# A change to a kernel

A Trainium2 kernel in raw Bass. Each change is traced through the code before it is run; then its result is given, and at the end why.

## The inputs

The reference program's inputs, by name, type and shape:

~~~text
x: float32 [3125, 32]
src: int32 [100000]
dst: int32 [100000]
edge_attr_4: float32 [100000, 4]
L0_gnn_W1: float32 [64, 64]
L0_gnn_b1: float32 [64]
L0_gnn_W2: float32 [64, 128]
L0_gnn_b2: float32 [128]
L0_gnn_W3: float32 [128, 64]
L0_gnn_b3: float32 [64]
L0_gnn_W4: float32 [64, 32]
L0_gnn_b4: float32 [32]
L2_gnn_weight: float32 [32, 32]
L2_gnn_bias: float32 [32]
L3_gnn_Wl1: float32 [32, 256]
L3_gnn_Wr1: float32 [32, 256]
L3_gnn_att1: float32 [8, 32]
L3_gnn_b1: float32 [32]
L3_gnn_g1: float32 [32]
L3_gnn_be1: float32 [32]
L3_gnn_Wl2: float32 [32, 256]
L3_gnn_Wr2: float32 [32, 256]
L3_gnn_att2: float32 [8, 32]
L3_gnn_b2: float32 [32]
L3_gnn_g2: float32 [32]
L3_gnn_be2: float32 [32]
L3_gnn_Wl3: float32 [32, 256]
L3_gnn_Wr3: float32 [32, 256]
L3_gnn_att3: float32 [8, 32]
L3_gnn_b3: float32 [32]
L3_gnn_g3: float32 [32]
L3_gnn_be3: float32 [32]
~~~

## The kernel

This version passes the check below. Parts that the changes do not touch are left out, as marked.

~~~python
from contextlib import ExitStack
import numpy as np
import concourse.bass as bass
from concourse import mybir
ALU = mybir.AluOpType
ACT = mybir.ActivationFunctionType
AX = mybir.AxisListType
F32 = mybir.dt.float32
BF16 = mybir.dt.bfloat16
I32 = mybir.dt.int32
P = 128
N = 3125
C = 32
E = 100000
W = -(-N // P)
LAST = N - (W - 1) * P
BLOCK = 256
BLOCKS = -(-E // BLOCK)
STEPS = -(-(BLOCKS + W - 1) // 8) * 8
SLOTS = 2 * STEPS
G = SLOTS // 8
HALF = G // 2
ROWS = 4
NO_NODE = 8191
HID = 64
H = 8
HC = H * C
LAYERS = 3
JB = 16
SG = SLOTS // JB
BIG = 1e30
EPS = 1e-5
TAB = C + 3 * C // 2
ZC = HC + H
DVE_SLOTS = 3
NT = -(-(W * P) // 512)
YT = -(-2 * W // 4)
assert G % 2 == 0 and SLOTS % JB == 0 and SG % 4 == 0
def build(nc, x, edge_blocks, L0, W_gcn, b_gcn, gat, out):
    with ExitStack() as ctx:
        def sb(name, shape, dt=F32):
            return ctx.enter_context(nc.sbuf_tensor(name, shape, dt))
        def sem(name):
            return ctx.enter_context(nc.semaphore(name))
        ps = ctx.enter_context(nc.psum_tensor("ps", [P, 8, 512], F32))
        table = nc.dram_tensor("table", [W * P, TAB], F32).ap()
        turned_dram = nc.dram_tensor("turned_dram", [G, P, 8 * P], BF16).ap()
        xs_dram = nc.dram_tensor("xs_dram", [G, P, 8 * C], F32).ap()
        X = sb("X", [P, W, C])
        T1 = sb("T1", [P, W, C])
        T2 = sb("T2", [P, W, C])
        nodecol = sb("nodecol", [P, 12, W])
        acc = sb("acc", [P, W, 272])
        src = sb("src", [P, SLOTS + 16])
        dloc = sb("dloc", [P, SLOTS])
        gone = sb("gone", [P, SLOTS])
        last = sb("last", [P, SLOTS], BF16)
        logit = sb("logit", [P, SLOTS, H])
# ... lines 59 to 64 left out
        rows = sb("rows", [P, 2, 8, TAB])
        xs = sb("xs", [P, 2, 8, C])
        lin = sb("lin", [P, 2, 8, H])
        hot = sb("hot", [P, 2, 8, P])
# ... lines 69 to 73 left out
        iota = sb("iota", [P, P])
# ... lines 75 to 100 left out
        block_no = sb("block_no", [P, 4], I32)
        win = sb("win", [P, 16, W + 1])
        win_i = sb("win_i", [P, 2, W + 1], I32)
        anyreset = sb("anyreset", [P, 2])
        resetrow = sb("resetrow", [1, 2, P])
        powers = [nodecol[:, 2, :], nodecol[:, 4, :], nodecol[:, 2, :], nodecol[:, 7, :], nodecol[:, 2, :]] \
            + [bn[:, 1, :]] * LAYERS + [nodecol[:, 2, :]]
        hotf = hot[:, :, :, :].rearrange("p b j n -> p (b j n)")
        selfcol = hotf[:, 0:4 * W * H].rearrange("p (k w h) -> p k w h", k=4, w=W)
        rest = hotf[:, 4 * W * H:4 * W * H + W * C].rearrange("p (w c) -> p w c", w=W)
        tabf = hotf[:, 0:W * TAB]
        tab = tabf.rearrange("p (w c) -> p w c", w=W)
        tabparts = tabf.bitcast(BF16).rearrange("p (w c) -> p w c", w=W)
        accf = acc[:, :, :].rearrange("p w c -> p (w c)")
        dst_i = accf[:, 0:1024].bitcast(I32)
        dst_all = accf[:, 1024:2048]
        junk = accf[:, 2048:3072]
        step_no = accf[:, 3072:3072 + STEPS + 4]
        step_win = accf[:, 3500:3500 + STEPS + 4]
        step_blk = accf[:, 3930:3930 + STEPS + 4]
        step_tmp = accf[:, 4360:4360 + STEPS + 4]
        spreads = [t.rearrange("p (g j h) -> p g j h", g=SG, j=JB)
                   for t in (logit[:, :, :].rearrange("p s h -> p (s h)"), accf[:, 0:SLOTS * H])]
        staged = hotf[:, 0:1024].rearrange("p (k c) -> p k c", k=2)
        o1 = order1[:, :, :].rearrange("p a b -> p (a b)")
# ... lines 126 to 128 left out
        blocks_f = o2[:, 0:4 * 1024].rearrange("p (g r) -> p g r", g=4)
        dstf = hot[:, 0, :, :].rearrange("p j n -> p (j n)")[:, 0:SLOTS]
        prevf = hot[:, 1, :, :].rearrange("p j n -> p (j n)")[:, 0:SLOTS]
        nodeslots = o1[:, 4 * 1024:4 * 1024 + 2 * SLOTS].rearrange("p (k s) -> p k s", k=2)
# ... lines 133 to 146 left out
        px = [o1[:, k * 2176:(k + 1) * 2176].rearrange("p (j c) -> p j c", j=8) for k in range(2)]
# ... lines 148 to 161 left out
        blocks_in = sem("blocks_in")
        blocks_floated = sem("blocks_floated")
        slots_turned = sem("slots_turned")
        slots_copied = sem("slots_copied")
        flags_spread = sem("flags_spread")
        flags_turned = sem("flags_turned")
        flags_copied = sem("flags_copied")
        table_ready = sem("table_ready")
        table_stored = sem("table_stored")
        begun = sem("begun")
        idx_ready = sem("idx_ready")
        gathered = [sem(f"gathered{b}") for b in range(2)]
        hot_made, hotb_made = sem("hot_made"), sem("hotb_made")
        px_made_pool = sem("px_made_pool")
        hot_turned = sem("hot_turned")
        turned_made = sem("turned_made")
        turned_stored = [sem(f"turned_stored{b}") for b in range(2)]
        turned_in = [sem(f"turned_in{b}") for b in range(2)]
        xwin_in = [sem(f"xwin_in{b}") for b in range(2)]
        xd_summed = sem("xd_summed")
        xs_copied = sem("xs_copied")
        lin_copied, prod_made, prod_summed = sem("lin_copied"), sem("prod_made"), sem("prod_summed")
        x_turned = sem("x_turned")
        xT_copied = sem("xT_copied")
        h1_summed, h1_made = sem("h1_summed"), sem("h1_made")
        h2_summed, h2_made = sem("h2_summed"), sem("h2_made")
        h3_summed, h3_made = sem("h3_summed"), sem("h3_made")
        agg_summed = sem("agg_summed")
        acc_added = sem("acc_added")
        srchot_made, degree_summed = sem("srchot_made"), sem("degree_summed")
        z_summed, logit_made = sem("z_summed"), sem("logit_made")
        xs_stored = [sem(f"xs_stored{b}") for b in range(2)]
        xs_in = [sem(f"xs_in{b}") for b in range(2)]
        px_made, p_made = sem("px_made"), sem("p_made")
        root_asked, root_done = sem("root_asked"), sem("root_done")
        order_staged = sem("order_staged")
        order_turned, order_copied = sem("order_turned"), sem("order_copied")
        back_asked, back_turned, back_copied = sem("back_asked"), sem("back_turned"), sem("back_copied")
        carry_asked, carry_turned = sem("carry_asked"), sem("carry_turned")
        small_asked, small_turned, small_copied = sem("small_asked"), sem("small_turned"), sem("small_copied")
        small_summed = sem("small_summed")
        zn_summed, zn_read = sem("zn_summed"), sem("zn_read")
        y_asked, y_turned, y_copied, y_summed = sem("y_asked"), sem("y_turned"), sem("y_copied"), sem("y_summed")
        bn_asked, bn_summed = sem("bn_asked"), sem("bn_summed")
        h3_biased, linked = sem("h3_biased"), sem("linked")
        out_stored = sem("out_stored")
        block = ctx.enter_context(nc.Block())
        def pipelined(eng, both, front, back):
            front(0, 0)
            with eng.Fori(0, HALF - 1) as i:
                both((i, 1), (i, 0))
                both((i + 1, 0), (i, 1))
            both((HALF - 1, 1), (HALF - 1, 0))
            back(HALF - 1, 1)
        def pipelined_by_three(eng, steps):
            end = HALF - 1
            steps((0, 0), None, None, None)
# ... lines 219 to 228 left out
        def pool_gathers(pool, pas):
            def group(i, b):
                done = pas * G + 2 * i + b
                pool.wait_ge(table_stored, 16 * (pas + 1))
                pool.wait_ge(idx_ready, done + 1)
                if pas == 0:
                    pool.wait_ge(x_turned, 2 * i + b + 1)
                elif pas < 3:
                    pool.wait_ge(agg_summed, done - 1)
                else:
                    pool.wait_ge(x_turned, (pas - 2) * G + 2 * i + b + 1)
                    pool.wait_ge(xs_copied, (pas - 3) * G + 2 * i + b + 1)
                pool.sem_inc(begun, 1)
                for j in range(8):
                    pool.indirect_dma_start(
                        rows[:, b, j, :], None, table,
                        bass.IndirectOffsetOnAxis(ap=idx[:, b, j:j + 1], axis=0)).then_inc(gathered[b], 16)
            with pool.Fori(0, HALF) as i:
                group(i, 0)
                group(i, 1)
        def weigh(eng, i, b, lo, hi):
            return eng.tensor_tensor(
                px[b][:, lo:hi, 0:HC].rearrange("p j (h c) -> p j h c", h=H),
                logit[:, bass.ds(16 * i + 8 * b + lo, hi - lo), :].unsqueeze(3).broadcast_to([P, hi - lo, H, C]),
                xs[:, b, lo:hi, :].unsqueeze(2).broadcast_to([P, hi - lo, H, C]), ALU.mult)
        def pool_weighs(pool, l):
            pool.wait_ge(weighed, l + 1)
            def group(i, b):
                pool.wait_ge(agg_summed, (3 + l) * G + 2 * i + b - 1)
                pool.wait_ge(xs_in[b], 16 * (l * HALF + i + 1))
                weigh(pool, i, b, DVE_SLOTS, 8).then_inc(px_made_pool, 1)
            with pool.Fori(0, HALF) as i:
                group(i, 0)
                group(i, 1)
        @block.gpsimd
        def _(pool):
            pool.iota(iota[:, :], [[1, P]], 0, 0, allow_small_or_imprecise_dtypes=True).then_inc(consts_made, 1)
            pool.memset(ones[:, :], 1.0).then_inc(consts_made, 1)
            pool.wait_ge(consts_made, 2)
            pool.affine_select(ident[:, :], ones[:, :], [[-1, P]], ALU.is_equal, 0.0, 0, 1).then_inc(consts_made, 1)
            pool.iota(step_no[:, 0:STEPS], [[1, STEPS]], 0, 0, allow_small_or_imprecise_dtypes=True).then_inc(consts_made, 1)
            pool.iota(step_no[:, STEPS:STEPS + 4], [[P, 4]], 0, 1, allow_small_or_imprecise_dtypes=True
                      ).then_inc(consts_made, 1)
            pool.iota(lastmask[:, :], [[0, 1]], 0, 1, allow_small_or_imprecise_dtypes=True).then_inc(consts_made, 1)
            pool.wait_ge(steps_made, 1)
            for g in range(4):
                pool.indirect_dma_start(
                    blocks_i[:, g, :], None, edge_blocks,
                    bass.IndirectOffsetOnAxis(ap=block_no[:, g:g + 1], axis=0)).then_inc(blocks_in, 16)
            pool_gathers(pool, 0)
            pool_gathers(pool, 1)
            pool_gathers(pool, 2)
            for l in range(LAYERS):
                pool_gathers(pool, 3 + l)
                pool_weighs(pool, l)
        def window_of(eng, code, k):
            return nc.s_assert_within(eng.snap((code >> (5 * k)) & 31), 0, W - 1,
                                      skip_runtime_bounds_check_because="DVE clamps the windows that it packs")
        def load_windows(sp, which, i, b):
            done = which * G + 2 * i + b
            sp.wait_ge(xd_summed, done + 1)
            code = sp.value_load(packed[0:1, bass.ds(2 * i + b, 1)], min_val=0, max_val=(1 << 20) - 1)
            for k in range(4):
                w = window_of(sp, code, k)
                sp.dma_start(xwin[:, b, k, :], table[bass.ds(w * P, P), C:TAB].bitcast(BF16)
                             ).then_inc(xwin_in[b], 16)
        def sp_pass0(sp):
            sp.wait_ge(table_stored, 16)
            def front(i, b):
                load_windows(sp, 0, i, b)
            def back(i, b):
                sp.wait_ge(turned_made, 2 * i + b + 1)
                sp.dma_start(turned_dram[bass.ds(2 * i + b, 1), :, :].rearrange("a p c -> (a p) c"),
                             turned[:, b, :]).then_inc(turned_stored[b], 16)
            pipelined(sp, lambda f, k: (front(*f), back(*k)), front, back)
            for b in range(2):
                sp.wait_ge(turned_stored[b], 16 * (HALF + 1))
        def sp_gather_side(sp, l):
            sp.wait_ge(table_stored, 16 * (l + 4))
            def front(i, b):
                load_windows(sp, l + 1, i, b)
                sp.dma_start(turned[:, b, :], turned_dram[bass.ds(2 * i + b, 1), :, :].rearrange("a p c -> (a p) c")
                             ).then_inc(turned_in[b], 16)
            def back(i, b):
                sp.wait_ge(xs_copied, l * G + 2 * i + b + 3)
                sp.dma_start(xs_dram[bass.ds(2 * i + b, 1), :, :].rearrange("a p c -> (a p) c"),
                             xs[:, b, :, :].rearrange("p j c -> p (j c)")).then_inc(xs_stored[b], 16)
            pipelined(sp, lambda f, k: (front(*f), back(*k)), front, back)
            for b in range(2):
                sp.wait_ge(xs_stored[b], 16 * ((l + 1) * HALF + 1))
        def sp_sum_side(sp, l):
            sp.wait_ge(x_turned, (l + 2) * G + 2)
            def group(i, b):
                sp.wait_ge(px_made, l * G + 2 * i + b + 1)
                sp.wait_ge(px_made_pool, l * G + 2 * i + b + 1)
                sp.dma_start(xs[:, b, :, :].rearrange("p j c -> p (j c)"),
                             xs_dram[bass.ds(2 * i + b, 1), :, :].rearrange("a p c -> (a p) c")
                             ).then_inc(xs_in[b], 16)
            with sp.Fori(0, HALF) as i:
                group(i, 0)
                group(i, 1)
        def store_table(sp, n):
            sp.wait_ge(table_ready, n + 1)
            sp.dma_start(table.rearrange("(w p) c -> p w c", p=P), tab[:, :, :]).then_inc(table_stored, 16)
        @block.sync
        def _(sp):
            full = BLOCKS // P
            sp.dma_start(dst_i[:, 0:full * BLOCK].rearrange("p (g r) -> p g r", g=full),
                         edge_blocks[0:full * P, BLOCK:2 * BLOCK].rearrange("(p g) r -> p g r", g=full)
                         ).then_inc(edges_in, 16)
            sp.wait_ge(x_zeroed, 2)
            sp.dma_start(dst_i[0:BLOCKS - full * P, full * BLOCK:(full + 1) * BLOCK],
                         edge_blocks[full * P:BLOCKS, BLOCK:2 * BLOCK]).then_inc(edges_in, 16)
            sp.dma_start(X[:, 0:W - 1, :], x[0:(W - 1) * P, :].rearrange("(w p) c -> p w c", p=P)).then_inc(x_in, 16)
            sp.dma_start(X[0:LAST, W - 1, :], x[(W - 1) * P:N, :]).then_inc(x_in, 16)
            store_table(sp, 0)
            sp_pass0(sp)
            store_table(sp, 1)
            store_table(sp, 2)
            for l in range(LAYERS):
                store_table(sp, 3 + l)
                sp_gather_side(sp, l)
                sp_sum_side(sp, l)
            sp.wait_ge(table_ready, 4 + LAYERS)
            sp.dma_start(out[0:(W - 1) * P, :].rearrange("(w p) c -> p w c", p=P), X[:, 0:W - 1, :]).then_inc(out_stored, 16)
            sp.dma_start(out[(W - 1) * P:N, :], X[0:LAST, W - 1, :]).then_inc(out_stored, 16)
            sp.wait_ge(out_stored, 32)
# ... lines 356 to 374 left out
            def front(i, b):
                g = 2 * i + b
                act.wait_ge(hot_turned, g + 1)
                act.wait_ge(turned_stored[b], 16 * (i + 1))
                act.activation(turned[:, b, :], ps[:, 0:2, :].rearrange("p k c -> p (k c)"), ACT.Copy
                               ).then_inc(turned_made, 1)
            def front2(i, b):
                act.wait_ge(x_turned, 2 * i + b + 3)
                act.activation(xT[:, b, :], ps[:, 3, :], ACT.Copy).then_inc(xT_copied, 1)
            def back(i, b):
                g = 2 * i + b
                act.wait_ge(h1_summed, g + 1)
                act.activation(h1, ps[:, 4, :], ACT.Relu, bias=bcol[:, 0:1]).then_inc(h1_made, 1)
            def back2(i, b):
                g = 2 * i + b
                act.wait_ge(h2_summed, g + 1)
                act.activation(h2, ps[:, 5:7, :].rearrange("p k c -> p (k c)"), ACT.Relu, bias=bcol[:, 1:2]
                               ).then_inc(h2_made, 1)
            def steps(ahead, f, k, behind):
                if k:
                    back(*k)
                    back2(*k)
                if f:
                    front2(*f)
                if ahead:
                    front(*ahead)
            pipelined_by_three(act, steps)
        def pair(b, k):
            n = 2 + 2 * ((4 * b + k) % 3)
            return ps[:, n:n + 2, :]
        def act_gather_side(act, l):
            base = (l + 1) * G
            def front(i, b):
                g = 2 * i + b
                act.wait_ge(gathered[b], 128 * ((3 + l) * HALF + i + 1))
                act.wait_ge(xs_stored[b], 16 * (l * HALF + i + 1))
                act.activation(xs[:, b, :, :], rows[:, b, :, 0:C], ACT.Copy).then_inc(xs_copied, 1)
                act.wait_ge(x_turned, base + g + 3)
                act.activation(xT[:, b, :], ps[:, b, :], ACT.Copy).then_inc(xT_copied, 1)
            def back(i, b):
                for k in range(4):
                    act.wait_ge(z_summed, l * 4 * G + 8 * i + 4 * b + k + 1)
                    act.activation(lin[:, b, 2 * k:2 * k + 2, :], pair(b, k)[:, :, HC:ZC], ACT.Copy
                                   ).then_inc(lin_copied, 1)
            def both(f, k):
                back(*k)
                front(*f)
            pipelined(act, both, front, back)
        def act_sum_side(act, l):
            act.wait_ge(back_copied, (l + 1) * SG // 4)
            act.activation(logit[:, :, :], logit[:, :, :], ACT.Exp).then_inc(weighed, 1)
            act.wait_ge(weighed, l + 1)
            def group(i, b):
                act.wait_ge(agg_summed, (3 + l) * G + 2 * i + b - 1)
                sl = bass.ds(16 * i + 8 * b, 8)
                act.activation(px[b][:, :, HC:HC + H], logit[:, sl, :], ACT.Copy).then_inc(p_made, 1)
                act.activation(px[b][:, :, HC + H:HC + 2 * H], endmax[:, sl, :], ACT.Copy).then_inc(p_made, 1)
            with act.Fori(0, HALF) as i:
                group(i, 0)
                group(i, 1)
        def act_small(act, n, rows_):
            act.wait_ge(small_turned, n + 1)
            for k in range(NT):
                c = min(512, W * P - 512 * k)
                act.activation(nodeT[0:rows_, 512 * k:512 * k + c], ps[0:rows_, k, 0:c], ACT.Copy
                               ).then_inc(small_copied, 1)
        def act_root(act, n):
            act.wait_ge(root_asked, n + 1)
            act.activation(root[:, 0:powers[n].shape[1]], powers[n], ACT.Sqrt).then_inc(root_done, 1)
        @block.scalar
        def _(act):
            act.wait_ge(weights_zeroed, 2 + LAYERS)
            for dst, srcw in weights:
                act.dma_start(dst, srcw).then_inc(weights_in, 16)
            for n in range(2 * SG // 4):
                act.wait_ge(flags_turned, n + 1)
                tile = (newF, newR)[n // (SG // 4)]
                k = n % (SG // 4)
                act.activation(tile[:, 4 * k:4 * k + 4, :].rearrange("p g e -> p (g e)"), ps[:, n % 8, :], ACT.Copy
                               ).then_inc(flags_copied, 1)
            act_pass0(act)
            act_small(act, 0, HID)
            for n in range(4):
                act_root(act, n)
            act_small(act, 1, C)
            act_root(act, 4)
            for l in range(LAYERS):
                act_small(act, 2 + l, C)
                act_gather_side(act, l)
                act.wait_ge(logit_made, (l + 1) * G)
                view = logit[:, :, :].rearrange("p (j g) h -> p g j h", j=JB)
                def stage_order(n):
                    for k in range(4):
                        ins = act.activation(staged[:, n % 2, k * P:(k + 1) * P].rearrange("p (j h) -> p j h", h=H),
                                             view[:, 4 * n + k, :, :], ACT.Copy)
                    ins.then_inc(order_staged, 1)
                stage_order(0)
                stage_order(1)
                for n in range(SG // 4):
                    act.wait_ge(order_turned, l * (SG // 4) + n + 1)
                    if n + 2 < SG // 4:
                        stage_order(n + 2)
                    act.activation(order1[:, 4 * n:4 * n + 4, :].rearrange("p g e -> p (g e)"), ps[:, n % 4, :],
                                   ACT.Copy).then_inc(order_copied, 1)
                act_sum_side(act, l)
                act.wait_ge(exp_asked, l + 1)
                act.activation(selfcol[:, 0:2, :, :], selfcol[:, 0:2, :, :], ACT.Exp).then_inc(exp_done, 1)
                for n in range(YT):
                    c = min(4, 2 * W - 4 * n) * P
                    act.wait_ge(y_turned, l * YT + n + 1)
                    act.activation(yT[:, 512 * n:512 * n + c], ps[:, 1 + n % 6, 0:c], ACT.Copy).then_inc(y_copied, 1)
                act_root(act, 5 + l)
            act_root(act, 5 + LAYERS)
        def pe_dst_rows(pe, b, bank):
            for j in range(8):
                q = 64 * (j % 2) + C
                for s in range(3):
                    mm = pe.matmul(ps[q:q + C, bank, (j // 2) * P:(j // 2 + 1) * P],
                                   xwin[:, b, j // 2, s * C:(s + 1) * C], turned[:, b, j * P:(j + 1) * P],
                                   start=(s == 0), stop=(s == 2))
            mm.then_inc(xd_summed, 1)
        def pe_src_rows(pe, b, bank):
            for j in range(8):
                q = 64 * (j % 2)
                for s in range(3):
                    mm = pe.matmul(ps[q:q + C, bank, (j // 2) * P:(j // 2 + 1) * P],
                                   rowparts[b][:, j, 2 * C + s * C:2 * C + (s + 1) * C], identb[:, :],
                                   start=(s == 0), stop=(s == 2))
            mm.then_inc(x_turned, 1)
        def pe_pass0(pe):
            def front_a(i, b):
                pe.wait_ge(hotb_made, 2 * i + b + 1)
                for j in range(8):
                    mm = pe.matmul(ps[:, j // 4, (j % 4) * P:(j % 4 + 1) * P], hotb[:, b, j, :], identb[:, :],
                                   start=True, stop=True)
                mm.then_inc(hot_turned, 1)
            def front_b(i, b):
                pe.wait_ge(turned_made, 2 * i + b + 1)
                pe.wait_ge(xwin_in[b], 64 * (i + 1))
                pe_dst_rows(pe, b, 3)
            def front_c(i, b):
                pe.wait_ge(gathered[b], 128 * (i + 1))
                pe_src_rows(pe, b, 3)
            def back_a(i, b):
                g = 2 * i + b
                pe.wait_ge(xT_copied, g + 1)
                pe.matmul(ps[:, 4, :], w1[:, :], xT[:, b, :], start=True, stop=True).then_inc(h1_summed, 1)
            def back_b(i, b):
                pe.wait_ge(h1_made, 2 * i + b + 1)
                for q in range(2):
                    mm = pe.matmul(ps[:, 5 + q, :], w2[:, q, :], h1, start=True, stop=True)
                mm.then_inc(h2_summed, 1)
            def back_c(i, b):
                pe.wait_ge(h2_made, 2 * i + b + 1)
                for j in range(8):
                    at = (j % 2) * 512 + (j // 2) * P
                    mm = pe.matmul(ps[:, 7, j * HID:(j + 1) * HID], h2[:, at:at + P], w3[:, :], start=True, stop=True)
                mm.then_inc(h3_summed, 1)
            def back_d(i, b):
                pe.wait_ge(h3_made, 2 * i + b + 1)
                pe.wait_ge(hot_made, 2 * i + b + 1)
                pe.wait_ge(acc_added, 8 * i + 4 * b + 1)
                for j in range(8):
                    k = j // 2
                    mm = pe.matmul(ps[:, 2, k * (HID + 1):(k + 1) * (HID + 1)], hot[:, b, j, :], h3[:, j, :],
                                   start=(j % 2 == 0), stop=(j % 2 == 1))
                mm.then_inc(agg_summed, 1)
            def steps(ahead, f, k, behind):
                for step, group in ((back_a, k), (front_b, f), (back_d, behind), (back_b, k), (front_c, f),
                                    (front_a, ahead), (back_c, k)):
                    if group:
                        step(*group)
            pipelined_by_three(pe, steps)
        def pe_gcn(pe, pas):
            base = pas * G
            def group(i, b):
                g = base + 2 * i + b
                if pas == 1:
                    pe.wait_ge(srchot_made, 4 * i + 2 * b + 2)
                    for j in range(8):
                        pe.matmul(ps[:, 7, 0:W], srchot[:, b, j, 0:P], srchot[:, b, j, P:P + W],
                                  start=False, stop=False, skip_group_check=True)
                pe.wait_ge(hot_made, g + 1)
                pe.wait_ge(gathered[b], 128 * (pas * HALF + i + 1))
                pe.wait_ge(acc_added, 4 * g - 3)
                for j in range(8):
                    k = j // 2
                    mm = pe.matmul(ps[:, b, k * 3 * C:(k + 1) * 3 * C], hotb[:, b, j, :],
                                   rowparts[b][:, j, 2 * C:5 * C],
                                   start=(j % 2 == 0), stop=(j % 2 == 1))
                mm.then_inc(agg_summed, 1)
            if pas == 1:
                pe.wait_ge(zeros_made, 1)
# ... lines 568 to 575 left out
        def pe_gather_side(pe, l):
            base = (l + 1) * G
            def front_a(i, b):
                pe.wait_ge(turned_in[b], 16 * (l * HALF + i + 1))
                pe.wait_ge(xwin_in[b], 64 * ((l + 1) * HALF + i + 1))
                pe_dst_rows(pe, b, b)
            def front_b(i, b):
                pe.wait_ge(gathered[b], 128 * ((3 + l) * HALF + i + 1))
                pe_src_rows(pe, b, b)
            def back(i, b):
                pe.wait_ge(xT_copied, base + 2 * i + b + 1)
                for k in range(4):
                    n = l * 4 * G + 8 * i + 4 * b + k
                    pe.wait_ge(prod_made, n + 1 + (b == 0 and k < 2))
                    for q in range(2):
                        mm = pe.matmul(pair(b, k)[:, q, 0:ZC], xT[:, b, k * P:(k + 1) * P], wcat[l][:, q, :],
                                       start=True, stop=True)
                    mm.then_inc(z_summed, 1)
            def both(f, k):
                front_a(*f)
                back(*k)
                front_b(*f)
# ... lines 598 to 610 left out
                pe.wait_ge(carry_asked, 4 * l + 2 * k + 2 + 2)
                pe.transpose(ps[:, 5, 0:1], carry[0:1, 2 * k + 1, :], ident[0:1, 0:1]).then_inc(carry_turned, 1)
            pe.wait_ge(back_asked, l + 1)
            for n in range(SG // 4):
                if n >= 4:
                    pe.wait_ge(back_copied, l * (SG // 4) + n - 3)
                for k in range(4):
                    mm = pe.transpose(ps[:, n % 4, k * P:(k + 1) * P], order1[:, 4 * n + k, :], ident[:, :])
                mm.then_inc(back_turned, 1)
        def pe_sum_side(pe, l):
            def group(i, b):
                g = l * G + 2 * i + b
                pe.wait_ge(hot_made, 3 * G + g + 1)
                pe.wait_ge(p_made, 2 * g + 2)
                pe.wait_ge(px_made, g + 3)
                pe.wait_ge(px_made_pool, g + 3)
                pe.wait_ge(acc_added, 12 * G + 4 * g - 3)
                for j in range(8):
                    mm = pe.matmul(ps[:, 4 * b + j // 2, 0:HC + 2 * H], hot[:, b, j, :], px[b][:, j, :],
                                   start=(j % 2 == 0), stop=(j % 2 == 1))
                mm.then_inc(agg_summed, 1)
            with pe.Fori(0, HALF) as i:
                group(i, 0)
                group(i, 1)
        def pe_small(pe, n, src_, cols, weight):
            pe.wait_ge(small_asked, n + 1)
            for w in range(W):
                mm = pe.transpose(ps[0:cols, w // 4, (w % 4) * P:(w % 4 + 1) * P], src_[:, w, 0:cols], ident[:, :])
            mm.then_inc(small_turned, 1)
            pe.wait_ge(small_copied, NT * (n + 1))
            if weight is not None:
                for w in range(W):
                    mm = pe.matmul(out_at(w), nodeT[0:cols, w * P:(w + 1) * P], weight, start=True, stop=True)
                mm.then_inc(small_summed, 1)
        def out_at(w):
            return ps[:, 7, w * C:(w + 1) * C] if w < 16 else ps[:, 0, (w - 16) * C:(w - 15) * C]
        def pe_self_sums(pe, l):
            for w in range(W):
                if w >= 8:
                    pe.wait_ge(zn_read, l * W + w - 7)
                pe.matmul(ps[:, w % 8, 0:ZC], nodeT[0:C, w * P:(w + 1) * P], wsum[l][:, :],
                          start=True, stop=True).then_inc(zn_summed, 1)
# ... lines 653 to 674 left out
        def _(pe):
            pe.sem_inc(xd_summed, 2)
            pe.sem_inc(x_turned, 2)
            for b in range(2):
                pe.sem_inc(turned_stored[b], 16)
                pe.sem_inc(xs_stored[b], 16)
            pe.sem_inc(xs_copied, 2)
            pe.sem_inc(prod_made, 3)
            pe.sem_inc(acc_added, 1)
            pe.wait_ge(consts_made, 6)
            pe.wait_ge(counts_made, 1)
            pe.matmul(ps[:, 0, 0:W - 1], ones[:, :], win[:, 0, 1:W], start=True, stop=True).then_inc(counts_summed, 1)
            pe.wait_ge(blocks_floated, 1)
            for g in range(4):
                for rp in range(2):
                    for k in range(4):
                        r, hf = 2 * rp + k // 2, k % 2
                        at = r * BLOCK + hf * P
                        mm = pe.transpose(ps[:, 2 * g + rp, k * P:(k + 1) * P], blocks_f[:, g, at:at + P], ident[:, :])
                    mm.then_inc(slots_turned, 1)
            pe.wait_ge(flags_spread, 1)
            for n in range(2 * SG // 4):
                spread = spreads[n // (SG // 4)].rearrange("p g j h -> p g (j h)")
                if n >= 8:
                    pe.wait_ge(flags_copied, n - 7)
                for k in range(4):
                    mm = pe.transpose(ps[:, n % 8, k * P:(k + 1) * P], spread[:, 4 * (n % (SG // 4)) + k, :], ident[:, :])
                mm.then_inc(flags_turned, 1)
            pe.wait_ge(flags_copied, 2 * SG // 4)
            for k in range(2):
                pe.wait_ge(carry_asked, 1)
                pe.transpose(ps[0:1, k, 0:P], anyreset[:, k:k + 1], ident[:, :]).then_inc(carry_turned, 1)
            pe.wait_ge(carry_asked, 2)
            pe.wait_ge(weights_made, 1)
            pe_pass0(pe)
            pe_small(pe, 0, acc, HID, w4[:, :])
            pe_gcn(pe, 1)
            pe_gcn(pe, 2)
            pe_small(pe, 1, T1, C, wg[:, :])
            for l in range(LAYERS):
                pe_small(pe, 2 + l, X, C, None)
                pe_self_sums(pe, l)
                pe_gather_side(pe, l)
                pe_order(pe, l)
                pe_sum_side(pe, l)
                pe_attention_out(pe, l)
        def wide(ap, cols):
            return ap.unsqueeze(2).broadcast_to([ap.shape[0], ap.shape[1], cols])
        def down(ap, k):
            return ap.unsqueeze(1).broadcast_to([ap.shape[0], k, ap.shape[1]])
        @block.vector
        def _(v):
            chain = [0]
            def link(ins):
                chain[0] += 1
                ins.then_inc(linked, 1)
                v.wait_ge(linked, chain[0])
            def tt(o, a, b, op):
                link(v.tensor_tensor(o, a, b, op))
            def ts(o, a, s1, s2, op0, op1=ALU.bypass):
                link(v.tensor_scalar(o, a, s1, s2, op0, op1))
            def stt(o, a, s_, b, op0, op1):
                link(v.scalar_tensor_tensor(o, a, s_, b, op0, op1))
            def cp(o, a):
                link(v.tensor_copy(o, a))
# ... lines 740 to 751 left out
            def layernorm(of):
                mean, var = nodecol[:, 1, :], nodecol[:, 2, :]
                link(v.tensor_reduce(mean, of, AX.X, ALU.add))
                ts(mean, mean, 1.0 / C, None, ALU.mult)
                tt(T2[:, :, :], of, wide(mean, C), ALU.subtract)
                tt(rest[:, :, :], T2[:, :, :], T2[:, :, :], ALU.mult)
                link(v.tensor_reduce(var, rest[:, :, :], AX.X, ALU.add))
                ts(var, var, 1.0 / C, EPS, ALU.mult, ALU.add)
                rsqrt()
                tt(X[:, :, :], T2[:, :, :], wide(var, C), ALU.mult)
            def give_table(of):
                hi, mid, lo = (tabparts[:, :, (2 + k) * C:(3 + k) * C] for k in range(3))
                cp(tab[:, :, 0:C], of)
                cp(hi, of)
                tt(T2[:, :, :], of, hi, ALU.subtract)
                cp(mid, T2[:, :, :])
                tt(T2[:, :, :], T2[:, :, :], mid, ALU.subtract)
                cp(lo, T2[:, :, :])
                v.sem_inc(table_ready, 1)
            def out_parts():
                return [(slice(0, 16), ps[:, 7, :].rearrange("p (w c) -> p w c", c=C)),
                        (slice(16, W), ps[:, 0, 0:(W - 16) * C].rearrange("p (w c) -> p w c", c=C))]
            def make_hot(i, b, to, made):
                v.tensor_tensor(to[:, b, :, :], wide(dloc[:, bass.ds(16 * i + 8 * b, 8)], P),
                                down(iota[:, :], 8), ALU.is_equal).then_inc(made, 1)
            def stage(pas, i, b):
                v.wait_ge(gathered[b], 128 * (pas * HALF + i + 1))
                v.tensor_copy(idx[:, b, :], src[:, bass.ds(16 * i + 8 * b + 16, 8)]).then_inc(idx_ready, 1)
            def add_steps(pas, i, b, banks, cols, between=()):
                g = pas * G + 2 * i + b
                v.wait_ge(agg_summed, g + 1)
                code = v.value_load(packed[0:1, bass.ds(2 * i + b, 1)], min_val=0, max_val=(1 << 20) - 1)
                for k in range(4):
                    w = window_of(v, code, k)
                    at = acc[:, bass.ds(w, 1), 0:cols].rearrange("p a c -> p (a c)")
                    v.wait_ge(acc_added, 4 * g + k + 1)
                    v.tensor_tensor(at, at, banks[k], ALU.add).then_inc(acc_added, 1)
                    if k < len(between):
                        between[k]()
            for t in [w1[:, :], w2[:, :, :]] + [w[:, :, :] for w in wcat]:
                v.memset(t, 0.0).then_inc(weights_zeroed, 1)
            v.sem_inc(px_made_pool, 2)
            v.sem_inc(px_made, 2)
            v.memset(dst_i[:, (BLOCKS // P) * BLOCK:], NO_NODE).then_inc(x_zeroed, 1)
            v.memset(X[:, W - 1, :], 0.0).then_inc(x_zeroed, 1)
            v.memset(zeros[:, :], 0.0).then_inc(zeros_made, 1)
            v.wait_ge(edges_in, 32)
            v.wait_ge(x_zeroed, 2)
            cp(dst_all, dst_i)
            for w in range(1, W):
                link(v.tensor_scalar(junk, dst_all, float(P * w), 0.0, ALU.is_lt, ALU.add, accum_out=win[:, 0, w:w + 1]))
            v.sem_inc(counts_made, 1)
            before, blk0, blk1, steps, some = (win[:, k, :] for k in range(1, 6))
            ends, starts, shift, incr = (win[:, k, :] for k in range(6, 10))
            link(v.memset(before[:, 0:1], 0.0))
# ... lines 807 to 861 left out
            def in_order(ap):
                return ap.rearrange("p (j g) -> p g j", j=JB).unsqueeze(3).broadcast_to([P, SG, JB, H])
# ... lines 864 to 906 left out
            def bias0(i, b):
                g = 2 * i + b
                v.wait_ge(h3_summed, g + 1)
                v.tensor_tensor(h3[:, :, 0:HID], ps[:, 7, :].rearrange("p (j c) -> p j c", j=8),
                                down(b3row[:, :], 8), ALU.add).then_inc(h3_biased, 1)
                v.wait_ge(h3_biased, g + 1)
                v.tensor_scalar(h3[:, :, 0:HID], h3[:, :, 0:HID], 0.0, None, ALU.max).then_inc(h3_made, 1)
            def steps0(ahead, f, k, behind):
                if ahead:
# ... lines 916 to 925 left out
            def add0(i, b):
                add_steps(0, i, b, [ps[:, 2, k * (HID + 1):(k + 1) * (HID + 1)] for k in range(4)], HID + 1)
# ... lines 928 to 946 left out
            def gcn(pas):
                def front(i, b):
                    if pas == 1:
                        sl = bass.ds(16 * i + 8 * b, 8)
                        v.tensor_tensor(srchot[:, b, :, 0:P], wide(src_b[:, sl], P), down(iota[:, :], 8), ALU.is_equal
                                        ).then_inc(srchot_made, 1)
                        v.tensor_tensor(srchot[:, b, :, P:P + W], wide(src_a[:, sl], W), down(iota[:, 0:W], 8),
                                        ALU.is_equal).then_inc(srchot_made, 1)
                    make_hot(i, b, hotb, hot_made)
                    stage(pas, i, b)
                def back(i, b):
                    add_steps(pas, i, b, [ps[:, b, k * 3 * C:(k + 1) * 3 * C] for k in range(4)], 3 * C)
# ... lines 959 to 985 left out
            def scans(l):
                begin = newF[:, :, :].rearrange("p a b -> p (a b)")
                end = newR[:, :, :].rearrange("p a b -> p (a b)")
                L = SG * P
                def carries(k, column, resets):
                    cp(carrycol[:, 2 * k:2 * k + 1], column)
                    v.sem_inc(carry_asked, 1)
                    v.wait_ge(carry_turned, 2 + 4 * l + 2 * k + 1)
                    cp(carry[0:1, 2 * k, :], ps[0:1, 4, 0:P])
                    link(v.memset(carry[0:1, 2 * k + 1, :], -BIG))
                    got = carry[0:1, 2 * k, :].rearrange("p (j h) -> p h j", h=H)
                    res = resets.rearrange("p (j h) -> p h j", h=H)
                    to = carry[0:1, 2 * k + 1, :].rearrange("p (j h) -> p h j", h=H)
                    for h in range(H):
                        if k == 0:
                            o, a, c = to[:, h, 1:JB], res[:, h, 0:JB - 1], got[:, h, 0:JB - 1]
                        else:
                            o, a, c = to[:, h, JB - 2::-1], res[:, h, JB - 1:0:-1], got[:, h, JB - 1:0:-1]
                        link(v.tensor_tensor_scan(o, a, c, -BIG, ALU.add, ALU.max))
                    v.sem_inc(carry_asked, 1)
                    v.wait_ge(carry_turned, 2 + 4 * l + 2 * k + 2)
                    cp(carrycol[:, 2 * k + 1:2 * k + 2], ps[:, 5, 0:1])
                    return carrycol[:, 2 * k + 1:2 * k + 2]
                v.wait_ge(order_copied, (l + 1) * (SG // 4))
                link(v.tensor_tensor_scan(o2, begin, o1, -BIG, ALU.add, ALU.max))
                c = carries(0, o2[:, L - 1:L], resetrow[0:1, 0, :])
                link(v.tensor_tensor_scan(o2, begin, o1, c, ALU.add, ALU.max))
                link(v.tensor_tensor_scan(o1[:, ::-1], end[:, ::-1], o2[:, ::-1], -BIG, ALU.add, ALU.max))
                c = carries(1, o1[:, 0:1], resetrow[0:1, 1, :])
                link(v.tensor_tensor_scan(o1[:, ::-1], end[:, ::-1], o2[:, ::-1], c, ALU.add, ALU.max))
                v.sem_inc(back_asked, 1)
                for n in range(SG // 4):
                    v.wait_ge(back_turned, l * (SG // 4) + n + 1)
                    m = ps[:, n % 4, :].rearrange("p (g j h) -> p g j h", g=4, j=JB)
                    for k in range(4):
                        lg = logit[:, 4 * n + k::SG, :]
                        tt(lg, lg, m[:, k, :, :], ALU.subtract)
                        ins = v.tensor_tensor(endmax[:, 4 * n + k::SG, :], m[:, k, :, :],
                                              wide(last[:, 4 * n + k::SG], H), ALU.mult)
                        if k == 3:
                            ins.then_inc(back_copied, 1)
                        else:
                            link(ins)
            for l in range(LAYERS):
                give_table(X[:, :, :])
                v.sem_inc(small_asked, 1)
                for w in range(W):
                    v.wait_ge(zn_summed, l * W + w + 1)
                    stt(prodself[:, w, :], ps[:, w % 8, 0:HC], 0.0, attrow[l][:, :], ALU.max, ALU.mult)
                    v.tensor_copy(lself[:, w, :], ps[:, w % 8, HC:ZC]).then_inc(zn_read, 1)
                selfsum = selfcol[:, 0, :, :]
                v.wait_ge(table_stored, 16 * (l + 4))
# ... lines 1038 to 1041 left out
                def front(i, b):
                    stage(3 + l, i, b)
                def back(i, b):
                    g = l * G + 2 * i + b
                    for k in range(4):
                        v.wait_ge(lin_copied, 4 * g + k + 1)
                        v.scalar_tensor_tensor(prod[b][:, 2 * k:2 * k + 2, :], pair(b, k)[:, :, 0:HC], 0.0,
                                               down(attrow[l][:, :], 2), ALU.max, ALU.mult).then_inc(prod_made, 1)
                    v.wait_ge(prod_made, 4 * g + 7)
                    sums = zsum[:, b, :]
                    v.tensor_reduce(sums, prod[b].rearrange("p j (h c) -> p (j h) c", h=H), AX.X, ALU.add
                                    ).then_inc(prod_summed, 1)
                    v.wait_ge(prod_summed, 2 * g + 1)
                    v.tensor_tensor(sums, sums, lin[:, b, :, :].rearrange("p j h -> p (j h)"), ALU.add
                                    ).then_inc(prod_summed, 1)
                    v.wait_ge(prod_summed, 2 * g + 2)
                    sl = bass.ds(16 * i + 8 * b, 8)
                    v.tensor_tensor(logit[:, sl, :], sums.rearrange("p (j h) -> p j h", h=H), wide(gone[:, sl], H),
                                    ALU.add).then_inc(logit_made, 1)
                pipelined(v, lambda f, k: (back(*k), front(*f)), front, back)
                link(v.memset(acc[:, :, :], 0.0))
                scans(l)
                def match(i, b):
                    make_hot(i, b, hot, hot_made)
                def weigh_rows(i, b):
                    v.wait_ge(xs_in[b], 16 * (l * HALF + i + 1))
                    weigh(v, i, b, 0, DVE_SLOTS).then_inc(px_made, 1)
                def add(i, b, between=()):
                    add_steps(3 + l, i, b, [ps[:, 4 * b + k, 0:HC + 2 * H] for k in range(4)], HC + 2 * H, between)
                v.wait_ge(weighed, l + 1)
                for b in range(2):
                    match(0, b)
                    weigh_rows(0, b)
                with v.Fori(0, HALF - 1) as i:
                    for b in range(2):
                        add(i, b, (lambda: match(i + 1, b), lambda: weigh_rows(i + 1, b)))
                for b in range(2):
                    add(HALF - 1, b)
                v.wait_ge(acc_added, 4 * G * (4 + l) + 1)
                a, s0, s1, m = (selfcol[:, k, :, :] for k in (2, 0, 1, 3))
                tt(a, acc[:, :, HC + H:HC + 2 * H], wide(empty[:, :], H), ALU.add)
                tt(m, a, lself[:, :, :], ALU.max)
                tt(s0, a, m, ALU.subtract)
                tt(s1, lself[:, :, :], m, ALU.subtract)
                v.sem_inc(exp_asked, 1)
                v.wait_ge(exp_done, l + 1)
                tt(a, acc[:, :, HC:HC + H], s0, ALU.mult)
                tt(a, a, s1, ALU.add)
                link(v.reciprocal(m, a))
                stt(s0, m, 1.0 / H, s0, ALU.mult, ALU.mult)
                stt(s1, m, 1.0 / H, s1, ALU.mult, ALU.mult)
                y4 = ysum.rearrange("p w (h c) -> p w h c", h=H)
                z4 = yself.rearrange("p w (h c) -> p w h c", h=H)
                tt(y4, acc[:, :, 0:HC].rearrange("p w (h c) -> p w h c", h=H),
                   s0.unsqueeze(3).broadcast_to([P, W, H, C]), ALU.mult)
                tt(z4, X[:, :, :].unsqueeze(2).broadcast_to([P, W, H, C]),
# ... lines 1098 to 1124 left out
def kernel(**inputs):
# ... lines 1126 to 1131 left out
    def given(name, a):
        a = _np.ascontiguousarray(a)
        arrays[f"in_{name}"] = a
        return nc.dram_tensor(f"in_{name}", a.shape, _mybir.dt.from_np(a.dtype), kind="ExternalInput").ap()
# ... lines 1136 to 1138 left out
    rows = [_np.concatenate([src, _np.zeros(pad, src.dtype)]), _np.concatenate([dst, none[1:]]),
            _np.concatenate([none[:1], dst, none[1:]])[:-1], _np.concatenate([dst[1:], none])]
# ... lines 1141 to 1147 left out
    out = nc.dram_tensor("out_0", (N, C), _mybir.dt.from_np(_np.dtype("float32")), kind="ExternalOutput").ap()
# ... lines 1149 to 1152 left out
~~~

## The check

Each version is built for the chip and then run in the instruction-level simulator with its race detector on. The run must end, and the outputs must be finite and agree with the reference within bounds. A version can fail by a data race, a semaphore race, a deadlock, NaN or inf, wrong values, a read of memory that it has not written, or a refusal by the build. The simulator fills memory that was never written with NaN and refuses most reads of bytes that still belong to an earlier tile.

## Change 1, to the kernel above

~~~diff
--- before.py
+++ after.py
@@ -35,7 +35,7 @@
 DVE_SLOTS = 3
 NT = -(-(W * P) // 512)
 YT = -(-2 * W // 4)
-assert G % 2 == 0 and SLOTS % JB == 0 and SG % 4 == 0
+assert G % 4 == 0 and SLOTS % JB == 0 and SG % 4 == 0
 def build(nc, x, edge_blocks, L0, W_gcn, b_gcn, gat, out):
     with ExitStack() as ctx:
         def sb(name, shape, dt=F32):
@@ -110,6 +110,8 @@
         rest = hotf[:, 4 * W * H:4 * W * H + W * C].rearrange("p (w c) -> p w c", w=W)
         tabf = hotf[:, 0:W * TAB]
         tab = tabf.rearrange("p (w c) -> p w c", w=W)
+        xsring = rows[:, :, :, :].rearrange("p b j c -> p (b j c)")[:, 0:4 * 8 * C].rearrange(
+            "p (q j c) -> p q j c", q=4, j=8)
         tabparts = tabf.bitcast(BF16).rearrange("p (w c) -> p w c", w=W)
         accf = acc[:, :, :].rearrange("p w c -> p (w c)")
         dst_i = accf[:, 0:1024].bitcast(I32)
@@ -171,7 +173,7 @@
         begun = sem("begun")
         idx_ready = sem("idx_ready")
         gathered = [sem(f"gathered{b}") for b in range(2)]
-        hot_made, hotb_made = sem("hot_made"), sem("hotb_made")
+        hot_made, hotb_made, halves_made = sem("hot_made"), sem("hotb_made"), sem("halves_made")
         px_made_pool = sem("px_made_pool")
         hot_turned = sem("hot_turned")
         turned_made = sem("turned_made")
@@ -191,7 +193,7 @@
         srchot_made, degree_summed = sem("srchot_made"), sem("degree_summed")
         z_summed, logit_made = sem("z_summed"), sem("logit_made")
         xs_stored = [sem(f"xs_stored{b}") for b in range(2)]
-        xs_in = [sem(f"xs_in{b}") for b in range(2)]
+        xs_in = [sem(f"xs_in{q}") for q in range(4)]
         px_made, p_made = sem("px_made"), sem("p_made")
         root_asked, root_done = sem("root_asked"), sem("root_done")
         order_staged = sem("order_staged")
@@ -246,20 +248,20 @@
             with pool.Fori(0, HALF) as i:
                 group(i, 0)
                 group(i, 1)
-        def weigh(eng, i, b, lo, hi):
+        def weigh(eng, i, q, lo, hi):
             return eng.tensor_tensor(
-                px[b][:, lo:hi, 0:HC].rearrange("p j (h c) -> p j h c", h=H),
-                logit[:, bass.ds(16 * i + 8 * b + lo, hi - lo), :].unsqueeze(3).broadcast_to([P, hi - lo, H, C]),
-                xs[:, b, lo:hi, :].unsqueeze(2).broadcast_to([P, hi - lo, H, C]), ALU.mult)
+                px[q % 2][:, lo:hi, 0:HC].rearrange("p j (h c) -> p j h c", h=H),
+                logit[:, bass.ds(32 * i + 8 * q + lo, hi - lo), :].unsqueeze(3).broadcast_to([P, hi - lo, H, C]),
+                xsring[:, q, lo:hi, :].unsqueeze(2).broadcast_to([P, hi - lo, H, C]), ALU.mult)
         def pool_weighs(pool, l):
             pool.wait_ge(weighed, l + 1)
-            def group(i, b):
-                pool.wait_ge(agg_summed, (3 + l) * G + 2 * i + b - 1)
-                pool.wait_ge(xs_in[b], 16 * (l * HALF + i + 1))
-                weigh(pool, i, b, DVE_SLOTS, 8).then_inc(px_made_pool, 1)
-            with pool.Fori(0, HALF) as i:
-                group(i, 0)
-                group(i, 1)
+            def group(i, q):
+                pool.wait_ge(agg_summed, (3 + l) * G + 4 * i + q - 1)
+                pool.wait_ge(xs_in[q], 16 * (l * (G // 4) + i + 1))
+                weigh(pool, i, q, DVE_SLOTS, 8).then_inc(px_made_pool, 1)
+            with pool.Fori(0, G // 4) as i:
+                for q in range(4):
+                    group(i, q)
         @block.gpsimd
         def _(pool):
             pool.iota(iota[:, :], [[1, P]], 0, 0, allow_small_or_imprecise_dtypes=True).then_inc(consts_made, 1)
@@ -318,15 +320,15 @@
                 sp.wait_ge(xs_stored[b], 16 * ((l + 1) * HALF + 1))
         def sp_sum_side(sp, l):
             sp.wait_ge(x_turned, (l + 2) * G + 2)
-            def group(i, b):
-                sp.wait_ge(px_made, l * G + 2 * i + b + 1)
-                sp.wait_ge(px_made_pool, l * G + 2 * i + b + 1)
-                sp.dma_start(xs[:, b, :, :].rearrange("p j c -> p (j c)"),
-                             xs_dram[bass.ds(2 * i + b, 1), :, :].rearrange("a p c -> (a p) c")
-                             ).then_inc(xs_in[b], 16)
-            with sp.Fori(0, HALF) as i:
-                group(i, 0)
-                group(i, 1)
+            def group(i, q):
+                sp.wait_ge(px_made, l * G + 4 * i + q + 1)
+                sp.wait_ge(px_made_pool, l * G + 4 * i + q + 1)
+                sp.dma_start(xsring[:, q, :, :].rearrange("p j c -> p (j c)"),
+                             xs_dram[bass.ds(4 * i + q, 1), :, :].rearrange("a p c -> (a p) c")
+                             ).then_inc(xs_in[q], 16)
+            with sp.Fori(0, G // 4) as i:
+                for q in range(4):
+                    group(i, q)
         def store_table(sp, n):
             sp.wait_ge(table_ready, n + 1)
             sp.dma_start(table.rearrange("(w p) c -> p w c", p=P), tab[:, :, :]).then_inc(table_stored, 16)
@@ -620,10 +622,10 @@
         def pe_sum_side(pe, l):
             def group(i, b):
                 g = l * G + 2 * i + b
-                pe.wait_ge(hot_made, 3 * G + g + 1)
+                pe.wait_ge(halves_made, 2 * g + 2)
                 pe.wait_ge(p_made, 2 * g + 2)
-                pe.wait_ge(px_made, g + 3)
-                pe.wait_ge(px_made_pool, g + 3)
+                pe.wait_ge(px_made, g + 5)
+                pe.wait_ge(px_made_pool, g + 5)
                 pe.wait_ge(acc_added, 12 * G + 4 * g - 3)
                 for j in range(8):
                     mm = pe.matmul(ps[:, 4 * b + j // 2, 0:HC + 2 * H], hot[:, b, j, :], px[b][:, j, :],
@@ -790,8 +792,8 @@
                         between[k]()
             for t in [w1[:, :], w2[:, :, :]] + [w[:, :, :] for w in wcat]:
                 v.memset(t, 0.0).then_inc(weights_zeroed, 1)
-            v.sem_inc(px_made_pool, 2)
-            v.sem_inc(px_made, 2)
+            v.sem_inc(px_made_pool, 4)
+            v.sem_inc(px_made, 4)
             v.memset(dst_i[:, (BLOCKS // P) * BLOCK:], NO_NODE).then_inc(x_zeroed, 1)
             v.memset(X[:, W - 1, :], 0.0).then_inc(x_zeroed, 1)
             v.memset(zeros[:, :], 0.0).then_inc(zeros_made, 1)
@@ -1061,22 +1063,36 @@
                 pipelined(v, lambda f, k: (back(*k), front(*f)), front, back)
                 link(v.memset(acc[:, :, :], 0.0))
                 scans(l)
-                def match(i, b):
-                    make_hot(i, b, hot, hot_made)
-                def weigh_rows(i, b):
-                    v.wait_ge(xs_in[b], 16 * (l * HALF + i + 1))
-                    weigh(v, i, b, 0, DVE_SLOTS).then_inc(px_made, 1)
-                def add(i, b, between=()):
-                    add_steps(3 + l, i, b, [ps[:, 4 * b + k, 0:HC + 2 * H] for k in range(4)], HC + 2 * H, between)
+                def match(i, q, half):
+                    v.tensor_tensor(hot[:, q % 2, 4 * half:4 * half + 4, :],
+                                    wide(dloc[:, bass.ds(32 * i + 8 * q + 4 * half, 4)], P), down(iota[:, :], 4),
+                                    ALU.is_equal).then_inc(halves_made, 1)
+                def weigh_rows(i, q):
+                    v.wait_ge(xs_in[q], 16 * (l * (G // 4) + i + 1))
+                    weigh(v, i, q, 0, DVE_SLOTS).then_inc(px_made, 1)
+                def step(add, make):
+                    work = () if make is None else (lambda: match(*make, 0), lambda: match(*make, 1),
+                                                    lambda: weigh_rows(*make))
+                    if add is None:
+                        for w in work:
+                            w()
+                    else:
+                        i, q = add
+                        add_steps(3 + l, 2 * i + q // 2, q % 2,
+                                  [ps[:, 4 * (q % 2) + k, 0:HC + 2 * H] for k in range(4)], HC + 2 * H, work)
                 v.wait_ge(weighed, l + 1)
-                for b in range(2):
-                    match(0, b)
-                    weigh_rows(0, b)
-                with v.Fori(0, HALF - 1) as i:
-                    for b in range(2):
-                        add(i, b, (lambda: match(i + 1, b), lambda: weigh_rows(i + 1, b)))
-                for b in range(2):
-                    add(HALF - 1, b)
+                step(None, (0, 0))
+                step(None, (0, 1))
+                with v.Fori(0, G // 4 - 1) as i:
+                    step((i, 0), (i, 2))
+                    step((i, 1), (i, 3))
+                    step((i, 2), (i + 1, 0))
+                    step((i, 3), (i + 1, 1))
+                end = G // 4 - 1
+                step((end, 0), (end, 2))
+                step((end, 1), (end, 3))
+                step((end, 2), None)
+                step((end, 3), None)
                 v.wait_ge(acc_added, 4 * G * (4 + l) + 1)
                 a, s0, s1, m = (selfcol[:, k, :, :] for k in (2, 0, 1, 3))
                 tt(a, acc[:, :, HC + H:HC + 2 * H], wide(empty[:, :], H), ALU.add)
~~~

### Trace

1. Hunks in order.
 - The assert becomes `G % 4 == 0`.
 - `xsring` is a new view of the first 4*8*32 = 1024 floats of `rows`.
 - `halves_made` is a new semaphore, and `xs_in` grows from two semaphores to four.
 - `weigh` and `pool_weighs` index by a quarter `q`, read `xsring[:, q]` and write `px[q % 2]`; the Pool loop makes G//4 trips.
 - `sp_sum_side` fills `xsring[:, q]` instead of `xs[:, b]`.
 - `pe_sum_side` waits on `halves_made` 2g+2 and on both px semaphores at g+5.
 - The two px seeds go from 2 to 4.
 - The vector sum side makes `hot` in halves, unrolls four groups per trip and puts three pieces of work between the four adds.

2. Constants. BLOCKS = 391 and W = 25, so STEPS = 52*8 = 416 and SLOTS = 832. G = 104, HALF = 52, G//4 = 26 and SG = 52. The assert holds. TAB = 32+48 = 80, so `rows` has 2*8*80 = 1280 floats per partition. The ring takes 1024: all of buffer 0 and 384 floats of buffer 1. It adds no space and stays in bounds.

3. Do the new writes into `rows` meet the gather pass still using it? The first ring fill follows `sp.wait_ge(x_turned, (l + 2) * G + 2)`. The seed is 2, pass 0 adds G and each layer adds G, so after layer l the total is exactly (l+2)G+2. Every `pe_src_rows` of the layer has therefore finished reading, and each stood behind `gathered[b]` at 128 times a trip count, so the gather writes have landed too.

4. ScalarE also reads `rows`, in `act.activation(xs[:, b, :, :], rows[:, b, :, 0:C], ...)`. SP's last `back` waits for `xs_copied` at l*G + 103 + 3 = (l+1)G + 2. With the seed of 2, that is every copy of the layer. SP issues the ring DMAs after that wait, so this reader is closed as well.

5. Can the next layer's gathers overwrite the ring while it is read? `pool_gathers` for pass 4+l first waits on `table_stored` at 16*(5+l). That store waits on `table_ready`, which VectorE raises in the next `give_table`, after adding all groups. Each add waits on `agg_summed`, and PE waited for `px_made` and `px_made_pool` before that sum. Both readers of the ring are finished.

6. Ring reuse. For group g = 4i+q, SP waits for px_made >= lG+g+1. Less the seed of 4, that is lG+g-3 groups weighed.
 - g = 0..3 at l = 0: thresholds 1..4, met by the seed.
 - g = 4: threshold 5, so group 0, the former owner of slot 0, is weighed.
 - g = 103: threshold 104, so groups 0..99 are weighed; 99 was the last owner of slot 3.
 The same holds for Pool's semaphore, so neither reader is overtaken.

7. Can a wait on `xs_in[q]` be met by the wrong DMA? Each semaphore gets 16 per fill and 26 fills per layer; the wait is 16*(26l+i+1). The next fill of q cannot issue until both readers of the previous one have passed their wait and completed. The Trainium skill's DMA page warns that two DMAs in flight on one semaphore can fill each other's count; here only one is ever in flight per semaphore.

8. `xs_dram` reads. `sp_gather_side` ends with `xs_stored[b]` at 16*((l+1)*HALF+1) for both b, so all stores have landed before the loads. The next layer's stores follow a `table_stored` wait that lies behind all weighing.

9. Group coverage on VectorE. Groups 0 and 1 are made first. Trip i of 0..24 adds 4i, 4i+1, 4i+2, 4i+3 and makes 4i+2, 4i+3, 4i+4, 4i+5. Trip 24 makes up to 101. The tail with end = 25 adds 100 and makes 102, adds 101 and makes 103, then adds 102 and 103. All 104 groups are made and added once. `add_steps(3 + l, 2 * i + q // 2, q % 2, ...)` gives 2*(2i+q//2)+q%2 = 4i+q, the right packed code and `acc_added` count.

10. Is `hot[q % 2]` or `px[q % 2]` overwritten under PE? The work for g+2 runs inside the add of g, after `v.wait_ge(agg_summed, g + 1)`, so PE has finished group g. Pool waits at (3+l)G+g-1, which covers groups 0..g-2. The four-slot ring does not loosen the two-slot px. Before the first match, `weighed` and the earlier `order_copied` wait in `scans` put the use of `staged`, which shares `hot`, in the past.

11. PE's new thresholds. `halves_made` gets 2 per group and 208 per layer; 2g+2 with g including lG needs both halves of group g. The px waits at g+5 are seed 4 plus g+1 groups. VectorE's queue is strict FIFO on the Trainium skill's PSUM page, so a later half cannot stand in. `hot_made` loses its layer increments and the printed layer wait on it is gone too; its other printed waits are in pass 0 and the GCN passes.

12. Slot indices. `32*i + 8*q + 4*half` with 4 columns reaches 800+24+4+4 = 832, the end of `dloc`. Pool's slice from 32i+8q+3 of length 5 ends at the same place. `xs_dram` index 4i+q ends at 103.

13. Is there a cycle? Groups 0..3 fill on seeds. VectorE and Pool weigh 0 and 1 with `agg_summed` already at (3+l)G; PE sums 0 and 1; VectorE adds 0 and weighs 2 from a full slot. Group 4's fill needs only group 0's weighing. In the tail's last two steps nothing more is made and `acc_added` reaches 4G(4+l)+1. Every wait looks back, so no cycle forms.

14. PSUM is unchanged: group parity picks banks 0-3 or 4-7, and PE's `acc_added` wait at 12G+4g-3 still covers the adds of g-2. The closures take `make` per `step` call, and three works fit `k < len(between)`. `weigh` keeps its operand shapes, with SBUF operands only for Pool.

15. Left-out lines may hold other views of `rows`, and `pe_attention_out` is unseen. The vector loop also has twice the loaded window registers per trip; the Trainium skill does not say how many there are. Neither is counted as a fault.

16. Weighing: no printed line breaks. The riskiest access is the first ring DMA into `rows`; the `x_turned` wait, with the `xs_copied` wait of the last `back`, closes it. A pass is expected.

Verdict before the run: it passes the check (chance of passing: 88 in 100).

### Result

The version passed the check.

## Why change 1 passed

A near version failed with a semaphore race:

~~~text
SemaphoreRace: DVE (I-8810) waits for semaphore $160 xs_in0 >= 16, which can be met by SP (I-1429) (incremented it to 16) and also by SP (I-1447) (incremented it to 32): on hardware the wait may pass after either.
~~~

From that version to this one:

~~~diff
--- before.py
+++ after.py
@@ -194,5 +194,5 @@
         z_summed, logit_made = sem("z_summed"), sem("logit_made")
         xs_stored = [sem(f"xs_stored{b}") for b in range(2)]
-        xs_in = [sem(f"xs_in{b}") for b in range(2)]
+        xs_in = [sem(f"xs_in{q}") for q in range(4)]
         px_made, p_made = sem("px_made"), sem("p_made")
         root_asked, root_done = sem("root_asked"), sem("root_done")
@@ -258,5 +258,5 @@
             def group(i, q):
                 pool.wait_ge(agg_summed, (3 + l) * G + 4 * i + q - 1)
-                pool.wait_ge(xs_in[q % 2], 16 * (l * HALF + 2 * i + q // 2 + 1))
+                pool.wait_ge(xs_in[q], 16 * (l * (G // 4) + i + 1))
                 weigh(pool, i, q, DVE_SLOTS, 8).then_inc(px_made_pool, 1)
             with pool.Fori(0, G // 4) as i:
@@ -326,5 +326,5 @@
                 sp.dma_start(xsring[:, q, :, :].rearrange("p j c -> p (j c)"),
                              xs_dram[bass.ds(4 * i + q, 1), :, :].rearrange("a p c -> (a p) c")
-                             ).then_inc(xs_in[q % 2], 16)
+                             ).then_inc(xs_in[q], 16)
             with sp.Fori(0, G // 4) as i:
                 for q in range(4):
@@ -1069,5 +1069,5 @@
                                     ALU.is_equal).then_inc(halves_made, 1)
                 def weigh_rows(i, q):
-                    v.wait_ge(xs_in[q % 2], 16 * (l * HALF + 2 * i + q // 2 + 1))
+                    v.wait_ge(xs_in[q], 16 * (l * (G // 4) + i + 1))
                     weigh(v, i, q, 0, DVE_SLOTS).then_inc(px_made, 1)
                 def step(add, make):
~~~

The easiest place to break is the completion count of the four ring loads. The px seeds are 4, so SP's thresholds 1 to 4 for groups 0 to 3 in layer 0 are met at once and four loads may be in flight. `xs_in = [sem(f"xs_in{q}") for q in range(4)]` gives each slot its own count. The next load of slot q waits for px_made and px_made_pool of lG+4i+q+1, of which 4 are the seed: both readers weighed the group four back, so both have passed their `xs_in[q]` wait. One load per semaphore is in flight.

The near version incremented `xs_in[q % 2]`, so groups 0 and 2 shared xs_in0. Group 0's wait is 16 and group 2's is 32, and nothing puts group 2's load after group 0's wait or after the completion of group 0's load. The message reports this: DVE I-8810 waits for 16, which SP I-1429 (to 16) or I-1447 (to 32) can meet; these are likely the loads of groups 0 and 2. The deciding rule, one semaphore per in-flight slot, is in the Trainium skill's DMA page: one DMA's early engine completions can fill another's count. On a chip, group 0 could then be weighed from stale partitions (not run).

The trace in hindsight. The forecast was right. Step 7 decided it: 26 fills per slot and layer, a wait of 16*(26l+i+1), and no refill before both readers pass. It rests on step 6, whose thresholds recount: 5 for group 4 means one group weighed above the seed, and 104 for group 103 means 100. Step 16 named the first write into `rows` as riskiest; that line holds, while the near run shows the shared count as a place that did break. The pass settles, for the build and the simulator, step 15's doubts about unseen views of `rows` and about the registers.

To carry over. When a change deepens a ring of DMA loads, count the loads that the seeds allow in flight, and check that each has its own semaphore, or that every increment a wait does not count is ordered after that wait or after the increments it counts, and that a slot's refill waits for every reader of the slot to finish.
